# A change to a kernel

A Trainium2 kernel in Tile for eight cores. Each change is traced through the code before it is run; then its result is given, and at the end why.

## The inputs

From the reference program:

~~~python
kernel_name = 'mk_seq_preln_d1_jaxref_r8_dd3721'
_drawn_inputs = setup_float32
def setup_float32(seed: int=0):
    np.random.seed(seed)
    _w = jnp.asarray
    def _L0_attn_setup():
        import jax, jax.numpy as jnp
        import numpy as np
        B, L, D_IN, D_OUT, H, WIN = (1, 256, 128, 128, 16, 64)
        D_H = D_OUT // H
        key = jax.random.key(0)
        ks = jax.random.split(key, 5)
        s = 0.02
        return {'x': jax.random.normal(ks[0], (B, L, D_IN), dtype=jnp.float32), 'Wq': jax.random.normal(ks[1], (D_IN, D_OUT), dtype=jnp.float32) * s, 'Wk': jax.random.normal(ks[2], (D_IN, D_OUT), dtype=jnp.float32) * s, 'Wv': jax.random.normal(ks[3], (D_IN, D_OUT), dtype=jnp.float32) * s, 'Wo': jax.random.normal(ks[4], (D_OUT, D_IN), dtype=jnp.float32) * s}
    _L0_attn_in = _L0_attn_setup()
    def _L0_ffn_setup():
        import jax, jax.numpy as jnp
        import numpy as np
        TOP_K = 2
        CAPACITY_FACTOR = 1.0
        key = jax.random.key(0)
        ks = jax.random.split(key, 4)
        sl, bs, hs, ffn, E = (256, 8, 128, 512, 8)
        x = jax.random.normal(ks[0], (sl, bs, hs), dtype=jnp.float32)
        w_router = jax.random.normal(ks[1], (hs, E), dtype=jnp.float32) * 0.02
        w1 = jax.random.normal(ks[2], (E, hs, ffn), dtype=jnp.float32) * 0.02
        w2 = jax.random.normal(ks[3], (E, ffn, hs), dtype=jnp.float32) * 0.02
        bias = jnp.zeros((1, 1, hs), dtype=jnp.float32)
        return {'x': x, 'w_router': w_router, 'w1': w1, 'w2': w2, 'bias': bias}
    _L0_ffn_in = _L0_ffn_setup()
    _d = {'L0_attn_x': _L0_attn_in['x'], 'L0_attn_Wq': _L0_attn_in['Wq'], 'L0_attn_Wk': _L0_attn_in['Wk'], 'L0_attn_Wv': _L0_attn_in['Wv'], 'L0_attn_Wo': _L0_attn_in['Wo'], 'L0_ffn_w_router': _L0_ffn_in['w_router'], 'L0_ffn_w1': _L0_ffn_in['w1'], 'L0_ffn_w2': _L0_ffn_in['w2'], 'L0_ffn_bias': _L0_ffn_in['bias']}
    _x0 = _d['L0_attn_x']
    _d['L0_attn_x'] = jax.random.normal(jax.random.fold_in(jax.random.key(0), 1), (8, 1024, 128), dtype=_x0.dtype)
    del _x0
    return _d
def setup_float32(seed=0):
    import zlib
    import numpy as np
    out = dict(_drawn_inputs(seed))
    spreads = {'L0_ffn_bias': (0.0, 0.1)}
    factors = {'L0_attn_Wq': 8.0,
     'L0_attn_Wk': 8.0,
     'L0_attn_Wv': 8.0,
     'L0_attn_Wo': 7.971,
     'L0_ffn_w_router': 5.303,
     'L0_ffn_w1': 4.756,
     'L0_ffn_w2': 4.689}
    for name, (base, spread) in spreads.items():
        noise = np.random.default_rng([zlib.crc32(name.encode()), seed]).standard_normal(out[name].shape)
        drawn = base * np.exp(spread * noise) if base else spread * noise
        out[name] = jnp.asarray(drawn.astype(out[name].dtype))
    for name, factor in factors.items():
        out[name] = (out[name] * factor).astype(out[name].dtype)
    return out
def setup_inputs():
    return {k: jnp.asarray(v).astype(jnp.bfloat16) for k, v in setup_float32(0).items()}
~~~

## The kernel

This version passes the check below. Parts that the changes do not touch are left out, as marked.

~~~python
import ml_dtypes
import numpy as np
import concourse.bass as bass
from concourse import mybir
F32 = mybir.dt.float32
BF16 = mybir.dt.bfloat16
F16 = mybir.dt.float16
ALU = mybir.AluOpType
AF = mybir.ActivationFunctionType
AX = mybir.AxisListType
CORES = ("core_a", "core_b", "hbm")
SSCALE = 2.0**-16
def input_shard_spec():
    return {"L0_attn_x": (CORES, None, None)}
def _consts():
    p = np.arange(128)
    s = p // 32
    i = p % 32
    ident = np.eye(128)
    selT = (i[:, None] == i[None, :]).astype(np.float32)
    c = np.arange(96)
    age = c[None, :] - i[:, None]
    tri = np.where((age >= 0) & (age < 64), 0.0, -30000.0)
    tri4 = np.tile(tri, (1, 4))
    hm = np.repeat(((p // 8) % 4)[:, None] == np.arange(4)[None, :], 32, axis=1)
    vm = np.repeat(s[:, None] == np.arange(4)[None, :], 8, axis=1)
    ca = np.concatenate([ident, selT, tri4, hm, vm], 1).astype(np.float16)
    iota = np.tile((1000 + np.arange(128))[None, :], (128, 1))
    lstrict = (p[:, None] < p[None, :]).astype(np.float32)
    cb = np.concatenate([lstrict, iota], 1).astype(np.float16)
    tb = np.tile(-1e-6 * np.arange(8), (128, 2))
    cf = tb.astype(np.float32)
    sones = (((np.arange(32) // 8)[None, :] == s[:, None]) * SSCALE).astype(ml_dtypes.bfloat16)
    lt = np.repeat((np.arange(8)[None, :] < np.arange(8)[:, None]), 8, axis=1)
    j = np.arange(192)
    ok = (j[None, :] > p[:, None]) & (j[None, :] <= p[:, None] + 64)
    fm = np.where(np.stack([ok & (j[None, :] >= 64), ok] + [ok] * 6), 0.0, -1.0)
    fm = fm.reshape(4, 2, 128, 192).transpose(0, 2, 1, 3).reshape(4, 128, 384)
    return ca, cb, cf, sones, lt.astype(np.float32), fm.astype(np.float32)
def kernel(tc, ins, outs):
    nc = tc.nc
    x, out = ins["L0_attn_x"], outs[0]
    pid = nc.sync.partition_id()
    ca_d, cb_d, cf_d, so_d, lt_d, fm_d = [nc.inline_tensor(a, name=f"cst{k}") for k, a in enumerate(_consts())]
    Q = range(4)
    ET = mybir.EngineType
    with (
        tc.tile_pool(name="w", bufs=1) as wp,
        tc.tile_pool(name="act", bufs=1) as ap,
        tc.tile_pool(name="tmp", bufs=2) as tp,
        tc.tile_pool(name="psb", bufs=2, space=bass.MemoryType.PSUM) as pb,
        tc.tile_pool(name="psa", bufs=2, space=bass.MemoryType.PSUM) as pa,
        tc.tile_pool(name="pss", bufs=2, space=bass.MemoryType.PSUM) as pss,
    ):
        big = lambda: pb.tile([128, 2, 512], F32, name="big")
        accb = lambda: pa.tile([128, 512], F32, name="accb")
        sm = lambda: pss.tile([128, 512], F32, name="sm")
        sm16 = lambda: pss.tile([128, 1024], F16, name="sm16", tag="sm")
        xv = x[0].rearrange("(q p c) d -> p q c d", q=4, c=2)
        xsa = ap.tile([128, 4, 2, 128], BF16, name="xs")
        xs = [xsa[:, q] for q in Q]
        ca = wp.tile([128, 800], F16, name="ca")
        cf = wp.tile([128, 16], F32, name="cf")
        cb = wp.tile([128, 256], F16, name="cb")
        sones = wp.tile([128, 32], BF16, name="sones")
        wqkv = [wp.tile([128, 128], BF16, name=f"wqkv{k}") for k in range(4)]
        wr = wp.tile([128, 8], BF16, name="wr")
        bias = wp.tile([128, 128], BF16, name="bias")
        lt = wp.tile([128, 64], F32, name="lt")
        w1 = wp.tile([128, 8, 512], BF16, name="w1")
        w2 = wp.tile([128, 8, 4, 128], BF16, name="w2")
        nc.sync.dma_start(out=xs[0], in_=xv[:, 0])
        nc.scalar.dma_start(out=ca[:, 0:128], in_=ca_d[:, 0:128])
        nc.sync.dma_start(out=xs[1], in_=xv[:, 1])
        nc.scalar.dma_start(out=wqkv[0][:], in_=ins["L0_attn_Wq"][:, :])
        nc.sync.dma_start(out=wqkv[1][:], in_=ins["L0_attn_Wk"][:, :])
        nc.scalar.preload_act_table_set("natural_log_exp_and_others")
        nc.sync.dma_start(out=wqkv[2][:], in_=ins["L0_attn_Wv"][:, :])
        nc.sync.dma_start(out=ca[:, 128:800], in_=ca_d[:, 128:800])
        nc.sync.dma_start(out=xs[2], in_=xv[:, 2])
        nc.sync.dma_start(out=xs[3], in_=xv[:, 3])
        nc.sync.dma_start(out=sones[:], in_=so_d[:, :])
        nc.sync.dma_start(out=wqkv[3][:], in_=ins["L0_attn_Wo"][:, :])
        nc.sync.dma_start(out=wr[:], in_=ins["L0_ffn_w_router"][:, :])
        nc.sync.dma_start(out=cf[:], in_=cf_d[:, :])
        nc.sync.dma_start(out=cb[:], in_=cb_d[:, :])
        nc.sync.dma_start(out=bias[:], in_=ins["L0_ffn_bias"][0].broadcast_to([128, 128]))
        nc.sync.dma_start(out=lt[:], in_=lt_d[bass.ds(pid, 1), :].broadcast_to([128, 64]))
        for e2 in range(2):
            es = slice(4 * e2, 4 * e2 + 4)
            nc.sync.dma_start(out=w1[:, es], in_=ins["L0_ffn_w1"][es].rearrange("e h f -> h e f"))
        for e2 in range(2):
            es = slice(4 * e2, 4 * e2 + 4)
            nc.sync.dma_start(out=w2[:, es], in_=ins["L0_ffn_w2"][es].rearrange("e (f c) h -> f e c h", c=4))
        ident, selT, tri4 = ca[:, 0:128], ca[:, 128:256], ca[:, 256:640]
        hm = ca[:, 640:768].rearrange("p (s i) -> p s i", s=4)
        vm = ca[:, 768:800].rearrange("p (s d) -> p s d", s=4)
        lstrict, iota = cb[:, 0:128], [cb[:, 128:192], cb[:, 192:256]]
        ones = wp.tile([128, 128], F16, name="ones")
        mhalf = wp.tile([128, 2], F32, name="mhalf")
        nc.gpsimd.memset(mhalf[:], -0.5)
        eps = wp.tile([128, 1], F32, name="eps")
        nc.vector.memset(eps[:], 1e-5)
        nc.vector.memset(ones[:], 1.0)
        def bn(src):
            st = tp.tile([128, 2, 6], F32, name="st", bufs=4)
            mv = tp.tile([128, 2, 2], F32, name="mv", bufs=8)
            for c in range(2):
                nc.vector.bn_stats(out=st[:, c], in_=src[:, c])
            for c in range(2):
                nc.vector.bn_aggr(out=mv[:, c], in_=st[:, c])
            return mv
        def rstd_act(mv):
            r = tp.tile([128, 2], F32, name="rstd", bufs=8)
            nc.scalar.activation(r[:], mv[:, :, 1], AF.Ln, bias=eps[:])
            nc.scalar.activation(r[:], r[:], AF.Exp, scale=-0.5)
            return r
        def rstd_pool(mv):
            r = tp.tile([128, 2], F32, name="rstd", bufs=8)
            nc.gpsimd.tensor_scalar(out=r[:], in0=mv[:, :, 1], scalar1=1e-5, scalar2=None, op0=ALU.add)
            nc.gpsimd.tensor_tensor(out=r[:], in0=r[:], in1=mhalf[:], op=ALU.pow)
            return r
        def normalize(src, dst, mv, r):
            for c in range(2):
                nc.vector.tensor_scalar(
                    out=dst[:, c], in0=src[:, c], scalar1=mv[:, c, 0:1], scalar2=r[:, c : c + 1],
                    op0=ALU.subtract, op1=ALU.mult,
                )
        qT = [ap.tile([128, 320], F16, name=f"qT{q}") for q in Q]
        kx = [ap.tile([128, 8, 4, 32], F16, name=f"kx{q}") for q in Q]
        vx = [ap.tile([128, 8, 4, 4, 8], F16, name=f"vx{q}") for q in Q]
        kT = [ap.tile([128, 256], F16, name=f"kT{q}") for q in Q]
        vc = [ap.tile([128, 8, 4, 8], F16, name=f"vc{q}") for q in Q]
        xnT = [ap.tile([128, 256], F16, name=f"xnT{q}") for q in Q]
        nc.gpsimd.memset(qT[3][:, 256:320], 0.0)
        S = {}
        zr = wp.tile([128, 512], F16, name="zr")
# ... lines 138 to 141 left out
        def h_bn(q):
            S["mv", q] = bn(xs[q])
        def h_rs(q):
            S["r", q] = rstd_act(S["mv", q])
        def h_norm(q):
            xn = tp.tile([128, 2, 128], F16, name="xn", bufs=3)
            normalize(xs[q], xn, S["mv", q], S["r", q])
            S["xn", q] = xn
        def h_T(q):
            ps = sm16()
            for c in range(2):
                nc.tensor.transpose(ps[:, c * 128 : (c + 1) * 128], S["xn", q][:, c], ident)
            S["hps", q] = ps
        def h_xt(q):
            nc.vector.tensor_copy(
                out=xnT[q][:].rearrange("p (t c) -> p c t", c=2),
                in_=S["hps", q][:, 0:256].rearrange("p (c t) -> p c t", c=2),
            )
        def h_qk(q):
            ps = sm()
            S["qk", q] = ps
            nc.tensor.matmul(ps[:, 0:256], wqkv[0][:], xnT[q][:], start=True, stop=True)
            nc.tensor.matmul(ps[:, 256:512], wqkv[1][:], xnT[q][:], start=True, stop=True)
        def h_cp(q):
            ps = S["qk", q]
            nc.scalar.copy(kT[q][:], ps[:, 256:512])
            nc.scalar.copy(qT[q][:, 0:256], ps[:, 0:256])
            if q:
                nc.gpsimd.tensor_copy(out=qT[q - 1][:, 256:320], in_=qT[q][:, 0:64])
        def h_kx(q, lo=0, n=8):
            sh = [128, n, 4, 32]
            nc.vector.tensor_tensor(
                out=kx[q][:, lo : lo + n],
                in0=kT[q][:].rearrange("p (b i) -> p b i", i=32)[:, lo : lo + n].unsqueeze(2).broadcast_to(sh),
                in1=hm.unsqueeze(1).broadcast_to(sh), op=ALU.mult,
            )
        def h_v(q):
            ps = sm()
            for b in range(8):
                for s in range(4):
                    nc.tensor.matmul(
                        ps[32 * s : 32 * s + 32, 32 * b : 32 * b + 32], xnT[q][:, 32 * b : 32 * b + 32],
                        wqkv[2][:].rearrange("p (g s d) -> p g s d", g=4, s=4)[:, :, s], start=True, stop=True,
                    )
            S["v", q] = ps
        def h_vc(q, dve=False):
            ps = S["v", q]
            if dve:
                nc.vector.tensor_copy(out=vc[q][:].rearrange("p b g d -> p (b g d)"), in_=ps[:, 0:256])
            else:
                nc.scalar.copy(vc[q][:].rearrange("p b g d -> p (b g d)"), ps[:, 0:256])
        def h_vx(q):
            sh = [128, 32, 4, 8]
            nc.vector.tensor_tensor(
                out=vx[q][:].rearrange("p b g s d -> p (b g) s d"),
                in0=vc[q][:].rearrange("p b g d -> p (b g) d").unsqueeze(2).broadcast_to(sh),
                in1=vm.unsqueeze(1).broadcast_to(sh), op=ALU.mult,
            )
# ... lines 200 to 203 left out
        def sc(G, gp):
            q, u = divmod(G, 2)
            ps = big()
            S["sc", G, gp] = ps
            for gg in range(2):
                r = quads[2 * gp + gg]
                nc.tensor.matmul(
                    ps[:, gg, 0:384].rearrange("p (j k c) -> p j k c", j=4, k=3)[:, :, 0:3:2],
                    selT[r], tri2[r], start=True, stop=False, skip_group_check=True,
                )
            for j in range(4):
                b = 4 * u + j
                for gg in range(2):
                    r = quads[2 * gp + gg]
                    nc.tensor.matmul(
                        ps[:, gg, j * 96 : (j + 1) * 96], kx[q][r, b].rearrange("p s i -> p (s i)"),
                        qT[q][r, b * 32 : b * 32 + 96], start=False, stop=True, skip_group_check=True,
                    )
        def ex_(G, gp):
            P = tp.tile([128, 2, 384], BF16, name="P", bufs=6)
            nc.scalar.activation(P[:], S["sc", G, gp][:, :, 0:384], AF.Exp, scale=8.0**-0.5)
            S["P", G, gp] = P
        def pv(G):
            q, u = divmod(G, 2)
            Ps = [S["P", G, 0], S["P", G, 1]]
            if G == 0:
                acc[0] = accb()
            if u == 1 and q < 3:
                acc[q + 1] = accb()
            for j in range(4):
                b = 4 * u + j
                gb = 8 * q + b
                for qq in (q, q + 1):
                    lo, hi = max(32 * gb, 256 * qq), min(32 * gb + 96, 256 * qq + 256)
                    if lo >= hi or qq > 3:
                        continue
                    for k in range(2):
                        for g in range(4):
                            lhsT = vx[q][:, b, g].rearrange("p s d -> p (s d)") if k == 0 else sones[:]
                            oo = k * 256 - 256 * qq
                            nc.tensor.matmul(
                                acc[qq][quads[g], lo + oo : hi + oo], lhsT,
                                Ps[g // 2][:, g % 2, j * 96 + lo - 32 * gb : j * 96 + hi - 32 * gb],
                                start=(first[qq] < 4), stop=False, skip_group_check=True,
                            )
                            first[qq] += 1
        def warm(q, n):
            for k in range(n):
                nc.tensor.matmul(acc[q][:], zr[:, 0:128], zr[:], start=False, stop=False, skip_group_check=True)
        x2a = ap.tile([128, 4, 2, 128], F32, name="x2")
        xfa = ap.tile([128, 4, 2, 128], F16, name="xf")
        qva = ap.tile([128, 64, 2], F16, name="qv")
        x2, xf = [x2a[:, q] for q in Q], [xfa[:, q] for q in Q]
        sel = ap.tile([128, 4, 2, 8], F16, name="sel")
        lg = ap.tile([128, 4, 2, 8], F32, name="lg")
        m8 = ap.tile([128, 4, 2, 8], F32, name="m8")
        OHa = ap.tile([128, 4, 2, 8, 64], F16, name="OH")
        OH = [OHa[:, q] for q in Q]
        def p_ls(q):
            ls = tp.tile([128, 256], F32, name="ls", bufs=3)
            S["ls", q] = ls
            nc.scalar.activation(ls[:], acc[q][:, 256:512], AF.Ln)
            nc.scalar.activation(ls[:], ls[:], AF.Exp, scale=-1.0)
        def p_ctx(q):
            ls = S["ls", q]
            ctx = ap.tile([128, 256], F16, name=f"ctx{q}")
            nc.vector.scalar_tensor_tensor(
                out=ctx[:], in0=acc[q][:, 0:256], scalar=SSCALE, in1=ls[:], op0=ALU.mult, op1=ALU.mult
            )
            S["ctx", q] = ctx
        okr = ap.tile([128, 4, 256], F16, name="okr")
        bad = ap.tile([128, 1], mybir.dt.int32, name="bad")
        def p_chk(q):
            pr = tp.tile([128, 256], F32, name="pr")
            nc.vector.scalar_tensor_tensor(
                out=pr[:], in0=S["ls", q][:], scalar=2.0**60, in1=acc[q][:, 256:512], op0=ALU.min, op1=ALU.mult
            )
            nc.gpsimd.tensor_scalar(out=pr[:], in0=pr[:], scalar1=1.0, scalar2=None, op0=ALU.subtract)
            nc.gpsimd.tensor_tensor(out=pr[:], in0=pr[:], in1=pr[:], op=ALU.mult)
            nc.gpsimd.tensor_scalar(out=okr[:, q], in0=pr[:], scalar1=0.0025, scalar2=None, op0=ALU.is_le)
        def r_ok():
            ps = sm()
            for q in Q:
                nc.tensor.matmul(ps[:, 0:256], ones[:], okr[:, q], start=(q == 0), stop=(q == 3))
            nc.vector.tensor_reduce(out=bad[:], in_=ps[:, 0:256], axis=AX.X, op=ALU.min)
        def r_bad(redo):
            rv = nc.values_load(bad[0:1, 0:1], min_val=0, max_val=512)
            with tc.If(rv < 512):
                t1 = lambda n, shape, dt=F16: tp.tile([128, *shape], dt, name="bd" + n, bufs=1)
                B = big()
                qa, ka, na = t1("qa", [1024]), t1("ka", [1088]), t1("na", [1088])
                qq, kq, nq = t1("qq", [256]), t1("kq", [320]), t1("nq", [320])
                km, fm, v = t1("km", [4, 320]), t1("fm", [2, 192], F32), t1("v", [2, 128])
                sc_, mx, E = t1("sc", [4, 192], F32), t1("mx", [4], F32), t1("E", [4, 192])
                su, PT, cx, cT = t1("su", [4], F32), t1("PT", [2, 512]), t1("cx", [128]), t1("cT", [256])
                xsq, x2q, xfq, xfT = t1("xs", [2, 128]), t1("x2", [2, 128], F32), t1("xf", [2, 128]), t1("xT", [256])
                st, mv, r = t1("st", [2, 6], F32), t1("mv", [2, 2], F32), t1("r", [2], F32)
                lgq, mq, sq, qq2 = t1("lg", [16], F32), t1("m8", [16], F32), t1("se", [16]), t1("q2", [16, 2])
                tr = B[:, 1].bitcast(F16)
                with tc.For_i(0, 1):
                    nc.vector.memset(ka[:, 0:64], 0.0)
                    nc.vector.memset(na[:, 0:64], 0.0)
                    for q in Q:
                        nc.vector.tensor_copy(out=qa[:, 256 * q : 256 * q + 256], in_=qT[q][:, 0:256])
                        nc.vector.tensor_copy(out=ka[:, 256 * q + 64 : 256 * q + 320], in_=kT[q][:])
                        nc.vector.tensor_copy(out=na[:, 256 * q + 64 : 256 * q + 320], in_=xnT[q][:])
                with tc.For_i(0, 4) as q:
                    nc.sync.dma_start(out=fm[:].rearrange("p c j -> p (c j)"), in_=fm_d[bass.ds(q, 1)].rearrange("a p j -> (a p) j"))
                    nc.vector.tensor_copy(out=qq[:], in_=qa[:, bass.ds(q * 256, 256)])
                    nc.vector.tensor_copy(out=kq[:], in_=ka[:, bass.ds(q * 256, 320)])
                    nc.vector.tensor_copy(out=nq[:], in_=na[:, bass.ds(q * 256, 320)])
                    nc.vector.tensor_copy(out=xsq[:], in_=xsa[:, bass.ds(q, 1)].rearrange("p a c d -> p (a c) d"))
                    nc.vector.tensor_tensor(
                        out=km[:], in0=kq[:].unsqueeze(1).broadcast_to([128, 4, 320]),
                        in1=hm[:, :, 0:1].broadcast_to([128, 4, 320]), op=ALU.mult,
                    )
                    for c in range(2):
                        k0 = 128 * c
                        nc.tensor.matmul(B[:, 0, 0:128], nq[:, k0 : k0 + 128], wqkv[2][:], start=True, stop=True)
                        nc.tensor.matmul(B[0:64, 1, 0:128], nq[:, k0 + 128 : k0 + 192], wqkv[2][:], start=True, stop=True)
                        nc.vector.tensor_copy(out=v[:, 0], in_=B[:, 0, 0:128])
                        nc.vector.tensor_copy(out=v[0:64, 1], in_=B[0:64, 1, 0:128])
                        for g in range(4):
                            gs = slice(32 * g, 32 * g + 32)
                            for a in range(2):
                                nc.tensor.matmul(
                                    B[:, a, 0:384].rearrange("p (s j) -> p s j", s=2), qq[gs, k0 : k0 + 128],
                                    km[gs, 2 * a : 2 * a + 2, k0 : k0 + 192], start=True, stop=True,
                                )
                            for a in range(2):
                                nc.vector.scalar_tensor_tensor(
                                    out=sc_[:, 2 * a : 2 * a + 2], in0=fm[:, c].unsqueeze(1).broadcast_to([128, 2, 192]),
                                    scalar=1e30, in1=B[:, a, 0:384].rearrange("p (s j) -> p s j", s=2),
                                    op0=ALU.mult, op1=ALU.add,
                                )
                            nc.vector.tensor_reduce(out=mx[:], in_=sc_[:], axis=AX.X, op=ALU.max)
                            nc.vector.tensor_tensor(
                                out=sc_[:], in0=sc_[:], in1=mx[:].unsqueeze(2).broadcast_to([128, 4, 192]),
                                op=ALU.subtract,
                            )
                            nc.scalar.activation(sc_[:], sc_[:], AF.Exp, scale=8.0**-0.5)
                            nc.vector.tensor_reduce(out=su[:], in_=sc_[:], axis=AX.X, op=ALU.add)
                            nc.vector.reciprocal(out=su[:], in_=su[:])
                            nc.vector.tensor_tensor(
                                out=E[:], in0=sc_[:], in1=su[:].unsqueeze(2).broadcast_to([128, 4, 192]), op=ALU.mult
                            )
                            for s in range(4):
                                nc.tensor.transpose(tr[:, 128 * s : 128 * s + 128], E[:, s, 0:128], ident)
                                nc.tensor.transpose(tr[0:64, 512 + 128 * s : 640 + 128 * s], E[:, s, 128:192], ident)
                            nc.vector.tensor_copy(out=PT[:, 0], in_=tr[:, 0:512])
                            nc.vector.tensor_copy(out=PT[0:64, 1], in_=tr[0:64, 512:1024])
                            for s in range(4):
                                hs = slice(32 * g + 8 * s, 32 * g + 8 * s + 8)
                                ss = slice(128 * s, 128 * s + 128)
                                nc.tensor.matmul(
                                    B[:, 0, 8 * s : 8 * s + 8], PT[:, 0, ss], v[:, 0, hs], start=True, stop=False
                                )
                                nc.tensor.matmul(
                                    B[:, 0, 8 * s : 8 * s + 8], PT[0:64, 1, ss], v[0:64, 1, hs], start=False, stop=True
                                )
                            nc.vector.tensor_copy(out=cx[:, 32 * g : 32 * g + 32], in_=B[:, 0, 0:32])
                        nc.tensor.transpose(tr[:, 0:128], cx[:], ident)
                        nc.vector.tensor_copy(out=cT[:, k0 : k0 + 128], in_=tr[:, 0:128])
                    for c in range(2):
                        nc.tensor.matmul(
                            B[:, 0, c * 128 : c * 128 + 128], cT[:].rearrange("p (t c) -> p c t", c=2)[:, c], wqkv[3][:],
                            start=True, stop=True,
                        )
                    nc.vector.tensor_tensor(
                        out=x2q[:], in0=B[:, 0, 0:256].rearrange("p (c d) -> p c d", c=2), in1=xsq[:], op=ALU.add
                    )
                    for c in range(2):
# ... lines 376 to 378 left out
                    nc.scalar.activation(r[:], mv[:, :, 1], AF.Ln, bias=eps[:])
                    nc.scalar.activation(r[:], r[:], AF.Exp, scale=-0.5)
                    normalize(x2q, xfq, mv, r)
                    nc.vector.tensor_copy(out=xfa[:, bass.ds(q, 1)].rearrange("p a c d -> p (a c) d"), in_=xfq[:])
                    nc.vector.tensor_tensor(
                        out=x2a[:, bass.ds(q, 1)].rearrange("p a c d -> p (a c) d"), in0=x2q[:],
                        in1=bias[:].unsqueeze(1).broadcast_to([128, 2, 128]), op=ALU.add,
                    )
                    for c in range(2):
                        nc.tensor.transpose(tr[:, 128 * c : 128 * c + 128], xfq[:, c], ident)
                    nc.vector.tensor_copy(out=xfT[:], in_=tr[:, 0:256])
                    for c in range(2):
                        nc.tensor.matmul(
# ... lines 392 to 420 left out
        def p_wo(q):
            ps = sm()
            S["pps", q] = ps
            for c in range(2):
                nc.tensor.matmul(
                    ps[:, c * 128 : c * 128 + 128], S["ctx", q][:].rearrange("p (t c) -> p c t", c=2)[:, c], wqkv[3][:],
                    start=True, stop=True,
                )
        def p_res(q):
            ps = S["pps", q]
            nc.vector.tensor_tensor(
                out=x2[q], in0=ps[:, 0:256].rearrange("p (c d) -> p c d", c=2), in1=xs[q], op=ALU.add
            )
            S["mv2", q] = bn(x2[q])
            S["r2", q] = rstd_pool(S["mv2", q])
        def p_norm(q):
            normalize(x2[q], xf[q], S["mv2", q], S["r2", q])
            nc.gpsimd.tensor_tensor(
                out=x2[q], in0=x2[q], in1=bias[:].unsqueeze(1).broadcast_to([128, 2, 128]), op=ALU.add
            )
        def p_T(q):
            xt_ps = S["pps", q][:, 256:384].bitcast(F16)
            for c in range(2):
                nc.tensor.transpose(xt_ps[:, c * 128 : (c + 1) * 128], xf[q][:, c], ident)
        def p_xf(q):
            ps = S["pps", q]
            xfT = tp.tile([128, 256], F16, name="xfT")
            S["xfT", q] = xfT
            nc.vector.tensor_copy(out=xfT[:], in_=ps[:, 256:384].bitcast(F16))
        def p_lg(q):
            ps = S["pps", q]
            xfT = S["xfT", q]
            for c in range(2):
                nc.tensor.matmul(
                    ps[:, 384 + c * 8 : 392 + c * 8], xfT[:, c * 128 : (c + 1) * 128], wr[:], start=True, stop=True
                )
        def p_rt(q):
            ps = S["pps", q]
            nc.vector.tensor_tensor(
                out=lg[:, q], in0=ps[:, 384:400].rearrange("p (c e) -> p c e", c=2),
                in1=cf[:].rearrange("p (c e) -> p c e", c=2), op=ALU.add,
            )
            for c in range(2):
                nc.vector.max(out=m8[:, q, c], in_=lg[:, q, c])
            nc.vector.tensor_tensor(
                out=sel[:, q], in0=lg[:, q], in1=m8[:, q, :, 1:2].broadcast_to([128, 2, 8]), op=ALU.is_ge
            )
        def p_rk(q):
            ps = S["pps", q]
            nc.tensor.matmul(
                ps[:, 448:464], lstrict, sel[:, q].rearrange("p c e -> p (c e)"), start=True, stop=True
            )
        def p_qv(q):
            ps = S["pps", q]
            qv = qva[:, 16 * q : 16 * q + 16]
            nc.vector.scalar_tensor_tensor(
                out=qv, in0=sel[:, q].rearrange("p c e -> p (c e)").unsqueeze(2).broadcast_to([128, 16, 2]), scalar=1000.0, in1=ps[:, 448:464].unsqueeze(2).broadcast_to([128, 16, 2]),
                op0=ALU.mult, op1=ALU.add,
            )
        def p_oh(q, eng=None):
            qv = qva[:, 16 * q : 16 * q + 16]
            (eng or nc.vector).tensor_tensor(
                out=OH[q].rearrange("p c e (j k) -> p (c e) j k", k=2), in0=qv.unsqueeze(2).broadcast_to([128, 16, 32, 2]),
                in1=iota[0].rearrange("p (j k) -> p j k", k=2).unsqueeze(1).broadcast_to([128, 16, 32, 2]), op=ALU.is_equal,
            )
        W16 = ap.tile([128, 64, 2], F16, name="W16")
        ct = ap.tile([128, 8], F32, name="ct")
        ovf = ap.tile([128, 5], mybir.dt.int32, name="ovf")
        cts = ap.tile([128, 8, 8], F32, name="cts")
        rks = ap.tile([128, 64], F32, name="rks")
        ex = ap.tile([128, 8, 8], F32, name="rex")
        def r_cnt():
            cps = sm()
            S["cps"] = cps
            nc.tensor.matmul(cps[:, 0:64], ones[:], sel[:].rearrange("p q c e -> p (q c e)"), start=True, stop=True)
        def r_send(cc, recv):
            cps = S["cps"]
            nc.vector.tensor_reduce(
                out=ct[:], in_=cps[:, 0:64].rearrange("p (a e) -> p e a", e=8), axis=AX.X, op=ALU.add
            )
            S["inc"] = cc.remote_dma_broadcast_einops(cts[:], ct[:], remote_sem=recv, repeat="R p f -> S p R f")
        def r_flag():
            nc.vector.tensor_reduce(
                out=ovf[:, 0:4], in_=S["cps"][:, 0:64].rearrange("p (q a) -> p q a", q=4), axis=AX.X, op=ALU.max
            )
            nc.vector.tensor_reduce(out=ovf[:, 4:5], in_=S["cps"][:, 0:64], axis=AX.X, op=ALU.max)
        def r_over():
            rv = nc.values_load(ovf[0:1, 4:5], min_val=0, max_val=128)
            with tc.If(rv > 64):
                op = lambda n, *shape: tp.tile([128, *shape], F16, name="ov" + n, bufs=1)
                B = big()
                oh, ow, xg, wt = op("h", 2, 8, 64), op("w", 2, 8, 64), op("x", 8, 2, 64), op("t", 8, 128)
                h = tp.tile([128, 8, 4, 128], BF16, name="ovg", bufs=1)
# ... lines 514 to 582 left out
        def r_soft():
            l3 = lg[:].rearrange("p q c e -> p (q c) e")
            m3 = m8[:].rearrange("p q c e -> p (q c) e")
            d = tp.tile([128, 8, 8], F32, name="rd")
            nc.vector.tensor_tensor(out=d[:], in0=l3, in1=m3[:, :, 0:1].broadcast_to([128, 8, 8]), op=ALU.subtract)
            t = tp.tile([128, 8, 8], F32, name="rt")
# ... lines 589 to 592 left out
            se = tp.tile([128, 8], F32, name="se")
# ... lines 594 to 598 left out
        def r_valid(cc, recv):
            cc.wait_inc(recv, S["inc"], acquire=[cts[:]])
            cm = tp.tile([128, 8, 8], F32, name="cm")
            nc.vector.tensor_tensor(out=cm[:], in0=cts[:], in1=lt[:].rearrange("p (a b) -> p a b", a=8), op=ALU.mult)
            base = tp.tile([128, 8], F32, name="base")
            nc.vector.tensor_reduce(out=base[:], in_=cm[:].rearrange("p r e -> p e r"), axis=AX.X, op=ALU.add)
            rk = tp.tile([128, 8, 8], F32, name="rk")
# ... lines 606 to 613 left out
        mine = [ap.tile([128, 256], BF16, name=f"mine{q}") for q in Q]
        every = [ap.tile([128, 8, 256], BF16, name=f"every{q}") for q in Q]
        def f_gather(q, ps=None):
            if ps is None:
                S["xg", q] = tp.tile([128, 8, 2, 64], F16, name="xg")
                ps = big()
            S["gps", q] = ps
            for c in range(2):
                nc.tensor.matmul(
                    ps[:, c], xf[q][:, c], OH[q][:, c].rearrange("p e j -> p (e j)"), start=True, stop=True
                )
        def f_xg(q, ps=None):
            ps, xg = S["gps", q], S["xg", q]
            nc.scalar.copy(xg[:].rearrange("p e c j -> p c e j"), ps[:].rearrange("p c (e j) -> p c e j", e=8))
        def f_up(q, e2, ps=None):
            if ps is None:
                ps = big()
                S["h", q, e2] = tp.tile([128, 2, 4, 128], BF16, name="hT", bufs=12)
            for ee in range(2):
                e = 2 * e2 + ee
                for f in range(4):
                    nc.tensor.matmul(
                        ps[:, ee, f * 128 : f * 128 + 128], w1[:, e].rearrange("p (f c) -> p c f", c=4)[:, f],
                        S["xg", q][:, e].rearrange("p c j -> p (c j)"), start=True, stop=True,
                    )
            h = S["h", q, e2]
            nc.scalar.activation(h[:].rearrange("p a f s -> p a (f s)"), ps[:], AF.Gelu_apprx_tanh)
        def f_ow(q):
            ow = tp.tile([128, 2, 8, 64], F16, name="ow")
            S["ow", q] = ow
            nc.vector.tensor_tensor(
                out=ow[:].rearrange("p c e (j k) -> p (c e) j k", k=2),
                in0=OH[q].rearrange("p c e (j k) -> p (c e) j k", k=2),
                in1=W16[:, 16 * q : 16 * q + 16].unsqueeze(2).broadcast_to([128, 16, 32, 2]), op=ALU.mult,
            )
        def f_oht(q):
            tps = sm16()
            S["tps", q] = tps
            for e in range(8):
                for c in range(2):
                    nc.tensor.transpose(
                        tps[64 * c : 64 * c + 64, 128 * e : 128 * e + 128], S["ow", q][:, c, e], ident
                    )
        def f_ohc(q):
            OHT = tp.tile([128, 8, 128], F16, name="OHT")
            nc.vector.tensor_copy(out=OHT[:].rearrange("p e t -> p (e t)"), in_=S["tps", q][:])
            S["OHT", q] = OHT
        def f_down(q, e2, ps=None):
            if e2 % 2 == 0 and ps is None:
                S["y", q, e2 // 2] = accb()
            yv = S["y", q, e2 // 2][:].rearrange("p (e d) -> p e d", e=4)
            for ee in range(2):
                e = 2 * e2 + ee
                for f in range(4):
                    nc.tensor.matmul(
                        yv[:, e % 4], S["h", q, e2][:, ee, f], w2[:, e, f], start=(f == 0), stop=(f == 3)
                    )
        def f_ys(q, e4):
            if e4 == 0:
                S["ys", q] = tp.tile([128, 8, 128], F16, name="ys", bufs=3)
            nc.vector.tensor_copy(
                out=S["ys", q][:, 4 * e4 : 4 * e4 + 4], in_=S["y", q, e4][:].rearrange("p (e d) -> p e d", e=4)
            )
        def f_comb(q):
            ops = big()
            S["ops", q] = ops
            for e in range(8):
                for c in range(2):
                    nc.tensor.matmul(
                        ops[:, c, 0:128], S["OHT", q][64 * c : 64 * c + 64, e], S["ys", q][64 * c : 64 * c + 64, e],
                        start=(e == 0), stop=(e == 7),
                    )
        def f_out(q):
            ops = S["ops", q]
            nc.vector.tensor_tensor(
                out=mine[q][:].rearrange("p (c d) -> p c d", c=2), in0=ops[:, :, 0:128], in1=x2[q], op=ALU.add
            )
        def ship(q, cc, sem):
            inc = cc.remote_dma_broadcast_einops(every[q][:], mine[q][:], remote_sem=sem, repeat="R p f -> S p R f")
            cc.wait_inc(sem, inc, acquire=[every[q][:]])
            nc.sync.dma_start(
                out=out[:, 256 * q : 256 * q + 256, :].rearrange("r (p c) d -> p r (c d)", c=2), in_=every[q][:]
            )
        with tc.collective(
            replica_groups=[list(range(8))], shared_outs=[cts[:]] + [e[:] for e in every], sems=5
        ) as cc, tc.manual_schedule(engines={ET.PE, ET.Activation, ET.DVE}):
# ... lines 700 to 754 left out
            h_cp(3)
            h_vc(2, True)
            ex_(3, 0)
            ex_(3, 1)
# ... lines 759 to 761 left out
            h_v(3)
            h_vc(3, True)
            sc(4, 0)
            p_ls(0)
            p_ctx(0)
            p_chk(0)
# ... lines 768 to 778 left out
            p_chk(1)
# ... lines 780 to 785 left out
            p_T(0)
# ... lines 787 to 797 left out
            p_qv(0)
# ... lines 799 to 803 left out
            p_chk(2)
# ... lines 805 to 820 left out
            p_ctx(3)
            p_chk(3)
# ... lines 823 to 836 left out
            p_T(3)
# ... lines 838 to 840 left out
            p_lg(3)
# ... lines 842 to 844 left out
            r_ok()
# ... lines 846 to 921 left out
~~~

## The check

Each version is built for the chip and then run in the instruction-level simulator with its race detector on. The run must end, and the outputs must be finite and agree with the reference within bounds. A version can fail by a data race, a semaphore race, a deadlock, NaN or inf, wrong values, a read of memory that it has not written, or a refusal by the build. The simulator fills memory that was never written with NaN and refuses most reads of bytes that still belong to an earlier tile. Tile gives a tile its slot at its first write; tiles of one tag take their slots in the order in which the code first writes them, while other ready work may be reordered; a deadlock over slots is found when the kernel is built.

## Change 1, to the kernel above

~~~diff
--- before.py
+++ after.py
@@ -24,7 +24,8 @@
     tri4 = np.tile(tri, (1, 4))
     hm = np.repeat(((p // 8) % 4)[:, None] == np.arange(4)[None, :], 32, axis=1)
     vm = np.repeat(s[:, None] == np.arange(4)[None, :], 8, axis=1)
-    ca = np.concatenate([ident, selT, tri4, hm, vm], 1).astype(np.float16)
+    hmx = (p // 8)[:, None] == np.arange(16)[None, :]
+    ca = np.concatenate([ident, selT, tri4, hm, vm, hmx], 1).astype(np.float16)
     iota = np.tile((1000 + np.arange(128))[None, :], (128, 1))
     lstrict = (p[:, None] < p[None, :]).astype(np.float32)
     cb = np.concatenate([lstrict, iota], 1).astype(np.float16)
@@ -35,7 +36,6 @@
     j = np.arange(192)
     ok = (j[None, :] > p[:, None]) & (j[None, :] <= p[:, None] + 64)
     fm = np.where(np.stack([ok & (j[None, :] >= 64), ok] + [ok] * 6), 0.0, -1.0)
-    fm = fm.reshape(4, 2, 128, 192).transpose(0, 2, 1, 3).reshape(4, 128, 384)
     return ca, cb, cf, sones, lt.astype(np.float32), fm.astype(np.float32)
 def kernel(tc, ins, outs):
     nc = tc.nc
@@ -59,7 +59,7 @@
         xv = x[0].rearrange("(q p c) d -> p q c d", q=4, c=2)
         xsa = ap.tile([128, 4, 2, 128], BF16, name="xs")
         xs = [xsa[:, q] for q in Q]
-        ca = wp.tile([128, 800], F16, name="ca")
+        ca = wp.tile([128, 816], F16, name="ca")
         cf = wp.tile([128, 16], F32, name="cf")
         cb = wp.tile([128, 256], F16, name="cb")
         sones = wp.tile([128, 32], BF16, name="sones")
@@ -76,7 +76,7 @@
         nc.sync.dma_start(out=wqkv[1][:], in_=ins["L0_attn_Wk"][:, :])
         nc.scalar.preload_act_table_set("natural_log_exp_and_others")
         nc.sync.dma_start(out=wqkv[2][:], in_=ins["L0_attn_Wv"][:, :])
-        nc.sync.dma_start(out=ca[:, 128:800], in_=ca_d[:, 128:800])
+        nc.sync.dma_start(out=ca[:, 128:816], in_=ca_d[:, 128:816])
         nc.sync.dma_start(out=xs[2], in_=xv[:, 2])
         nc.sync.dma_start(out=xs[3], in_=xv[:, 3])
         nc.sync.dma_start(out=sones[:], in_=so_d[:, :])
@@ -94,6 +94,7 @@
             nc.sync.dma_start(out=w2[:, es], in_=ins["L0_ffn_w2"][es].rearrange("e (f c) h -> f e c h", c=4))
         ident, selT, tri4 = ca[:, 0:128], ca[:, 128:256], ca[:, 256:640]
         hm = ca[:, 640:768].rearrange("p (s i) -> p s i", s=4)
+        hmx = ca[:, 800:816]
         vm = ca[:, 768:800].rearrange("p (s d) -> p s d", s=4)
         lstrict, iota = cb[:, 0:128], [cb[:, 128:192], cb[:, 192:256]]
         ones = wp.tile([128, 128], F16, name="ones")
@@ -273,11 +274,14 @@
             S["ctx", q] = ctx
         okr = ap.tile([128, 4, 256], F16, name="okr")
         bad = ap.tile([128, 1], mybir.dt.int32, name="bad")
-        def p_chk(q):
-            pr = tp.tile([128, 256], F32, name="pr")
+        def p_pr(q):
+            pr = tp.tile([128, 256], F32, name="pr", bufs=4)
+            S["pr", q] = pr
             nc.vector.scalar_tensor_tensor(
                 out=pr[:], in0=S["ls", q][:], scalar=2.0**60, in1=acc[q][:, 256:512], op0=ALU.min, op1=ALU.mult
             )
+        def p_chk(q):
+            pr = S["pr", q]
             nc.gpsimd.tensor_scalar(out=pr[:], in0=pr[:], scalar1=1.0, scalar2=None, op0=ALU.subtract)
             nc.gpsimd.tensor_tensor(out=pr[:], in0=pr[:], in1=pr[:], op=ALU.mult)
             nc.gpsimd.tensor_scalar(out=okr[:, q], in0=pr[:], scalar1=0.0025, scalar2=None, op0=ALU.is_le)
@@ -292,10 +296,11 @@
                 t1 = lambda n, shape, dt=F16: tp.tile([128, *shape], dt, name="bd" + n, bufs=1)
                 B = big()
                 qa, ka, na = t1("qa", [1024]), t1("ka", [1088]), t1("na", [1088])
-                qq, kq, nq = t1("qq", [256]), t1("kq", [320]), t1("nq", [320])
-                km, fm, v = t1("km", [4, 320]), t1("fm", [2, 192], F32), t1("v", [2, 128])
+                qq, kq, nq = t1("qq", [128]), t1("kq", [192]), t1("nq", [192])
+                km, fm, v, v4 = t1("km", [4, 192]), t1("fm", [192], F32), t1("v", [2, 128]), t1("v4", [2, 32])
                 sc_, mx, E = t1("sc", [4, 192], F32), t1("mx", [4], F32), t1("E", [4, 192])
-                su, PT, cx, cT = t1("su", [4], F32), t1("PT", [2, 512]), t1("cx", [128]), t1("cT", [256])
+                su, PT, cx = t1("su", [4], F32), t1("PT", [2, 512]), t1("cx", [128])
+                cA, cT, hg = t1("cA", [1024]), t1("cT", [256]), t1("hg", [4])
                 xsq, x2q, xfq, xfT = t1("xs", [2, 128]), t1("x2", [2, 128], F32), t1("xf", [2, 128]), t1("xT", [256])
                 st, mv, r = t1("st", [2, 6], F32), t1("mv", [2, 2], F32), t1("r", [2], F32)
                 lgq, mq, sq, qq2 = t1("lg", [16], F32), t1("m8", [16], F32), t1("se", [16]), t1("q2", [16, 2])
@@ -307,63 +312,59 @@
                         nc.vector.tensor_copy(out=qa[:, 256 * q : 256 * q + 256], in_=qT[q][:, 0:256])
                         nc.vector.tensor_copy(out=ka[:, 256 * q + 64 : 256 * q + 320], in_=kT[q][:])
                         nc.vector.tensor_copy(out=na[:, 256 * q + 64 : 256 * q + 320], in_=xnT[q][:])
+                with tc.For_i(0, 8) as j:
+                    nc.sync.dma_start(out=fm[:], in_=fm_d[bass.ds(j, 1)].rearrange("a p j -> (a p) j"))
+                    nc.vector.tensor_copy(out=qq[:], in_=qa[:, bass.ds(j * 128, 128)])
+                    nc.vector.tensor_copy(out=kq[:], in_=ka[:, bass.ds(j * 128, 192)])
+                    nc.vector.tensor_copy(out=nq[:], in_=na[:, bass.ds(j * 128, 192)])
+                    nc.tensor.matmul(B[:, 0, 0:128], nq[:, 0:128], wqkv[2][:], start=True, stop=True)
+                    nc.tensor.matmul(B[0:64, 1, 0:128], nq[:, 128:192], wqkv[2][:], start=True, stop=True)
+                    nc.vector.tensor_copy(out=v[:, 0], in_=B[:, 0, 0:128])
+                    nc.vector.tensor_copy(out=v[0:64, 1], in_=B[0:64, 1, 0:128])
+                    with tc.For_i(0, 4) as g:
+                        nc.vector.tensor_copy(out=hg[:], in_=hmx[:, bass.ds(g * 4, 4)])
+                        nc.vector.tensor_copy(out=v4[:, 0], in_=v[:, 0, bass.ds(g * 32, 32)])
+                        nc.vector.tensor_copy(out=v4[0:64, 1], in_=v[0:64, 1, bass.ds(g * 32, 32)])
+                        nc.vector.tensor_tensor(
+                            out=km[:], in0=kq[:].unsqueeze(1).broadcast_to([128, 4, 192]),
+                            in1=hg[:].unsqueeze(2).broadcast_to([128, 4, 192]), op=ALU.mult,
+                        )
+                        for a in range(2):
+                            nc.tensor.matmul(
+                                B[:, a, 0:384].rearrange("p (s j) -> p s j", s=2), qq[:], km[:, 2 * a : 2 * a + 2],
+                                start=True, stop=True,
+                            )
+                        for a in range(2):
+                            nc.vector.scalar_tensor_tensor(
+                                out=sc_[:, 2 * a : 2 * a + 2], in0=fm[:].unsqueeze(1).broadcast_to([128, 2, 192]),
+                                scalar=1e30, in1=B[:, a, 0:384].rearrange("p (s j) -> p s j", s=2),
+                                op0=ALU.mult, op1=ALU.add,
+                            )
+                        nc.vector.tensor_reduce(out=mx[:], in_=sc_[:], axis=AX.X, op=ALU.max)
+                        nc.vector.tensor_tensor(
+                            out=sc_[:], in0=sc_[:], in1=mx[:].unsqueeze(2).broadcast_to([128, 4, 192]), op=ALU.subtract
+                        )
+                        nc.scalar.activation(sc_[:], sc_[:], AF.Exp, scale=8.0**-0.5)
+                        nc.vector.tensor_reduce(out=su[:], in_=sc_[:], axis=AX.X, op=ALU.add)
+                        nc.vector.reciprocal(out=su[:], in_=su[:])
+                        nc.vector.tensor_tensor(
+                            out=E[:], in0=sc_[:], in1=su[:].unsqueeze(2).broadcast_to([128, 4, 192]), op=ALU.mult
+                        )
+                        for s in range(4):
+                            nc.tensor.transpose(tr[:, 128 * s : 128 * s + 128], E[:, s, 0:128], ident)
+                            nc.tensor.transpose(tr[0:64, 512 + 128 * s : 640 + 128 * s], E[:, s, 128:192], ident)
+                        nc.vector.tensor_copy(out=PT[:, 0], in_=tr[:, 0:512])
+                        nc.vector.tensor_copy(out=PT[0:64, 1], in_=tr[0:64, 512:1024])
+                        for s in range(4):
+                            hs, ss = slice(8 * s, 8 * s + 8), slice(128 * s, 128 * s + 128)
+                            nc.tensor.matmul(B[:, 0, hs], PT[:, 0, ss], v4[:, 0, hs], start=True, stop=False)
+                            nc.tensor.matmul(B[:, 0, hs], PT[0:64, 1, ss], v4[0:64, 1, hs], start=False, stop=True)
+                        nc.vector.tensor_copy(out=cx[:, bass.ds(g * 32, 32)], in_=B[:, 0, 0:32])
+                    nc.tensor.transpose(tr[:, 0:128], cx[:], ident)
+                    nc.vector.tensor_copy(out=cA[:, bass.ds(j * 128, 128)], in_=tr[:, 0:128])
                 with tc.For_i(0, 4) as q:
-                    nc.sync.dma_start(out=fm[:].rearrange("p c j -> p (c j)"), in_=fm_d[bass.ds(q, 1)].rearrange("a p j -> (a p) j"))
-                    nc.vector.tensor_copy(out=qq[:], in_=qa[:, bass.ds(q * 256, 256)])
-                    nc.vector.tensor_copy(out=kq[:], in_=ka[:, bass.ds(q * 256, 320)])
-                    nc.vector.tensor_copy(out=nq[:], in_=na[:, bass.ds(q * 256, 320)])
+                    nc.vector.tensor_copy(out=cT[:], in_=cA[:, bass.ds(q * 256, 256)])
                     nc.vector.tensor_copy(out=xsq[:], in_=xsa[:, bass.ds(q, 1)].rearrange("p a c d -> p (a c) d"))
-                    nc.vector.tensor_tensor(
-                        out=km[:], in0=kq[:].unsqueeze(1).broadcast_to([128, 4, 320]),
-                        in1=hm[:, :, 0:1].broadcast_to([128, 4, 320]), op=ALU.mult,
-                    )
-                    for c in range(2):
-                        k0 = 128 * c
-                        nc.tensor.matmul(B[:, 0, 0:128], nq[:, k0 : k0 + 128], wqkv[2][:], start=True, stop=True)
-                        nc.tensor.matmul(B[0:64, 1, 0:128], nq[:, k0 + 128 : k0 + 192], wqkv[2][:], start=True, stop=True)
-                        nc.vector.tensor_copy(out=v[:, 0], in_=B[:, 0, 0:128])
-                        nc.vector.tensor_copy(out=v[0:64, 1], in_=B[0:64, 1, 0:128])
-                        for g in range(4):
-                            gs = slice(32 * g, 32 * g + 32)
-                            for a in range(2):
-                                nc.tensor.matmul(
-                                    B[:, a, 0:384].rearrange("p (s j) -> p s j", s=2), qq[gs, k0 : k0 + 128],
-                                    km[gs, 2 * a : 2 * a + 2, k0 : k0 + 192], start=True, stop=True,
-                                )
-                            for a in range(2):
-                                nc.vector.scalar_tensor_tensor(
-                                    out=sc_[:, 2 * a : 2 * a + 2], in0=fm[:, c].unsqueeze(1).broadcast_to([128, 2, 192]),
-                                    scalar=1e30, in1=B[:, a, 0:384].rearrange("p (s j) -> p s j", s=2),
-                                    op0=ALU.mult, op1=ALU.add,
-                                )
-                            nc.vector.tensor_reduce(out=mx[:], in_=sc_[:], axis=AX.X, op=ALU.max)
-                            nc.vector.tensor_tensor(
-                                out=sc_[:], in0=sc_[:], in1=mx[:].unsqueeze(2).broadcast_to([128, 4, 192]),
-                                op=ALU.subtract,
-                            )
-                            nc.scalar.activation(sc_[:], sc_[:], AF.Exp, scale=8.0**-0.5)
-                            nc.vector.tensor_reduce(out=su[:], in_=sc_[:], axis=AX.X, op=ALU.add)
-                            nc.vector.reciprocal(out=su[:], in_=su[:])
-                            nc.vector.tensor_tensor(
-                                out=E[:], in0=sc_[:], in1=su[:].unsqueeze(2).broadcast_to([128, 4, 192]), op=ALU.mult
-                            )
-                            for s in range(4):
-                                nc.tensor.transpose(tr[:, 128 * s : 128 * s + 128], E[:, s, 0:128], ident)
-                                nc.tensor.transpose(tr[0:64, 512 + 128 * s : 640 + 128 * s], E[:, s, 128:192], ident)
-                            nc.vector.tensor_copy(out=PT[:, 0], in_=tr[:, 0:512])
-                            nc.vector.tensor_copy(out=PT[0:64, 1], in_=tr[0:64, 512:1024])
-                            for s in range(4):
-                                hs = slice(32 * g + 8 * s, 32 * g + 8 * s + 8)
-                                ss = slice(128 * s, 128 * s + 128)
-                                nc.tensor.matmul(
-                                    B[:, 0, 8 * s : 8 * s + 8], PT[:, 0, ss], v[:, 0, hs], start=True, stop=False
-                                )
-                                nc.tensor.matmul(
-                                    B[:, 0, 8 * s : 8 * s + 8], PT[0:64, 1, ss], v[0:64, 1, hs], start=False, stop=True
-                                )
-                            nc.vector.tensor_copy(out=cx[:, 32 * g : 32 * g + 32], in_=B[:, 0, 0:32])
-                        nc.tensor.transpose(tr[:, 0:128], cx[:], ident)
-                        nc.vector.tensor_copy(out=cT[:, k0 : k0 + 128], in_=tr[:, 0:128])
                     for c in range(2):
                         nc.tensor.matmul(
                             B[:, 0, c * 128 : c * 128 + 128], cT[:].rearrange("p (t c) -> p c t", c=2)[:, c], wqkv[3][:],
@@ -764,7 +765,7 @@
             sc(4, 0)
             p_ls(0)
             p_ctx(0)
-            p_chk(0)
+            p_pr(0)
             ex_(4, 0)
             sc(4, 1)
             ex_(4, 1)
@@ -776,13 +777,14 @@
             warm(2, 1)
             p_ls(1)
             p_ctx(1)
-            p_chk(1)
+            p_pr(1)
             ex_(5, 0)
             sc(5, 1)
             ex_(5, 1)
             pv(4)
             p_wo(1)
             p_norm(0)
+            p_chk(0)
             p_T(0)
             p_xf(0)
             p_res(1)
@@ -795,13 +797,14 @@
             pv(5)
             p_rk(0)
             p_norm(1)
+            p_chk(1)
             p_qv(0)
             sc(7, 0)
             p_T(1)
             p_ls(2)
             p_oh(0)
             p_ctx(2)
-            p_chk(2)
+            p_pr(2)
             ex_(7, 0)
             sc(7, 1)
             ex_(7, 1)
@@ -818,8 +821,9 @@
             p_ls(3)
             nc.scalar.preload_act_table_set("gelu_apprx_tanh_and_others")
             p_norm(2)
+            p_chk(2)
             p_ctx(3)
-            p_chk(3)
+            p_pr(3)
             p_qv(1)
             f_up(0, 0)
             p_T(2)
@@ -834,15 +838,16 @@
             f_xg(1)
             f_up(0, 1)
             p_norm(3)
+            p_chk(3)
             p_T(3)
             p_qv(2)
             f_down(0, 0)
             p_xf(3)
+            r_ok()
             p_lg(3)
             f_up(0, 2)
             p_rt(3)
             f_down(0, 1)
-            r_ok()
             r_bad([(f_gather, 0), (f_xg, 0), (f_up, 0, 0), (f_gather, 1), (f_xg, 1), (f_up, 0, 1), (f_down, 0, 0), (f_up, 0, 2), (f_down, 0, 1)])
             r_cnt()
             p_rk(3)
~~~

### Trace

1. The diff, in order.
 - `_consts`: `hmx` [128,16] is appended to `ca`; `fm` keeps its stacked shape [8,128,192].
 - `ca` tile 800 to 816 columns; the DMA covers `ca[:, 128:816]`; new view `hmx = ca[:, 800:816]`.
 - `p_chk` splits into `p_pr` (VectorE, tag `pr`, now `bufs=4`) and `p_chk` (GpSimd, writes `okr[:, q]`).
 - `r_bad`: smaller `qq`, `kq`, `nq`, `km`, `fm`; new `v4`, `cA`, `hg`; the loop over q with Python loops over c and g becomes `For_i(0, 8) as j` with a nested `For_i(0, 4) as g`, then `For_i(0, 4) as q` for the projection. `B` banks 0 and 1 are used.
 - Schedule: `p_pr(q)` takes the place of `p_chk(q)`; `p_chk(q)` follows `p_norm(q)`; `r_ok()` moves from after `f_down(0, 1)` to before `p_lg(3)`.

2. Constant widths. 128 + 128 + 384 + 128 + 32 + 16 = 816, so the source and tile agree. `hm` stays at 640:768, `vm` at 768:800, and `hmx` at 800:816 is the last block. `(p // 8)[:, None] == np.arange(16)` gives 128 by 16, exact in fp16. `ca_d[:, 128:816]` writes the bytes before `hg` is copied from them, and Tile tracks that read.

3. `fm_d` shape. `np.stack([...] + [ok] * 6)` has 8 entries of [128,192]. `fm_d[bass.ds(j, 1)].rearrange("a p j -> (a p) j")` gives [128,192], the shape of `fm[:]`. Formerly block c of q was stacked entry 2q+c; now j is that index. j=0 has the extra `j >= 64` mask and j=7 is plain `ok`. Same masks.

4. Is each `pr` complete and unshared? `p_pr(0..3)` write four tiles of tag `pr` with four slots, so no write waits for an earlier `p_chk`. The first write is VectorE's: one PSUM input, `acc[q][:, 256:512]`, and one SBUF input, `ls`. `p_chk(q)` looks up `S["pr", q]`, set by `p_pr(q)` earlier in the text for every q: `p_pr(0)` precedes `p_norm(0)`, `p_pr(1)` precedes `p_norm(1)`, `p_pr(2)` comes before `ex_(7, 0)` and so before `p_norm(2)`, and `p_pr(3)` before `p_norm(3)`. The GpSimd ops touch only SBUF, as the Trainium skill's PSUM page requires. `acc` and `ls` are read last at the same VectorE position as before, so their slot release is unmoved.

5. The first `tensor_scalar` and the `tensor_tensor` work in place on one `pr` in a chain; the `is_le` op reads `pr` and writes `okr[:, q]`. Could the GpSimd chain run ahead of VectorE? Tile records the read after write on the tile and emits the semaphore. Each chain step reads the partitions that its own Q7 core wrote; a dependence is tracked there as well.

6. `r_ok` and the slots of tag `sm`, two slots. At its new place `pps` of 3 is live (until `p_qv(3)`) and `pps` of 2 occupied the other slot. The final reader of `pps` 2 is `p_qv(2)`, printed before `f_down(0, 0)`, hence before `r_ok()`. Between the new and old positions stand `p_lg(3)`, `f_up(0, 2)`, `p_rt(3)`, `f_down(0, 1)`: `f_up` takes `big`, `f_down` of e2=1 reuses `S["y", 0, 0]`, the others use `pps`. None takes `sm`, so the order of tiles within the tag is identical.

7. Does the earlier `r_ok` close a wait cycle? TensorE at `r_ok` needs `okr[:, 0..3]`. The last comes from GpSimd `p_chk(3)`, which needs `p_pr(3)` on VectorE, above `p_qv(1)`. GpSimd may have the `p_norm(3)` add before it, which needs VectorE `normalize` of 3, and that needs `rstd_pool`. None of these needs TensorE work after `r_ok`. VectorE before the reduce has `p_xf(3)`, waiting on `p_T(3)`, issued on TensorE before `r_ok`. The reduce then waits on the four matmuls, and `p_rt(3)` waits on `p_lg(3)`, which follows them. No loop closes. The group is `start=(q == 0)` to `stop=(q == 3)` in its own bank, contiguous on TensorE. `bad` is read later by `values_load`.

8. Redo path, slices. First trip j=0: `qa[0:128]`, `ka[0:192]`, `na[0:192]`. Middle trip j=3: 384:512 and 384:576. Last trip j=7: 896:1024 and 896:1088, inside 1024 and 1088. The old base 256q + k0 equals 128j. The copies into `qa`, `ka`, `na` are in the unchanged first loop, and `ka[:, 0:64]` is zeroed.

9. Does the wider contraction change scores? Formerly K was partitions 32g to 32g+31 with `hm` picking 8 of them. Now `hg = hmx[:, 4g:4g+4]`, column s one where p//8 = 4g+s, i.e. p from 32g+8s to 32g+8s+7. `km` is zero elsewhere, so the K=128 sum has the same eight products plus zeros. g=0 selects columns 0:4; g=3 selects 12:16. The N is 2 × 192 = 384 fp32, one bank.

10. Values. `v4[:, 0]` and `v4[0:64, 1]` take columns 32g to 32g+31 of `v`; the matmuls read `v4[:, 0, hs]` and `v4[0:64, 1, hs]` with hs inside 0:32. Rows 64 to 127 of `v4[:, 1]` are unwritten but never read; the same holds for rows 64 to 127 of `PT[:, 1]`. `E` rows are fully written.

11. Bank use inside the g trip: scores in banks 0 and 1, read into `sc_`; then `tr` (bank 1) receives the transposes, copied to `PT`; then context in `B[:, 0, 0:32]`. Each 8-column group opens and closes before the next `start=True`, so the cleared bits of the PSUM page's zero region hurt no open group. The `cx` copy ends the trip before the next score matmul writes bank 0; Tile orders it, and the loop's back edge is a full barrier.

12. `cx[:, bass.ds(g * 32, 32)]` on trips 0 to 3 fills 0:128, then the transpose reads all of it. `cA[:, bass.ds(j * 128, 128)]` fills 1024 columns over eight trips; `cT` reads 256q to 256q+255, up to 1024. Is a run-time destination slice legal? The unchanged `xfa[:, bass.ds(q, 1)]` write has that form, on VectorE into SBUF. A nested `For_i` costs registers; only j, g and products of them are held here. The Trainium skill does not say how many registers are free.

13. Other remaining readers. `cT[...]` as stationary for `wqkv[3]` is the same layout, since halves c=0 and 1 of the old `cT` are blocks 2q and 2q+1 of `cA`. `xsq` is still loaded with q. Parts of `r_bad` after it are left out; nothing printed there uses `fm` or `k0`. VectorE's two-SBUF-input ops all start at partition 0.

14. Space: `pr` +2048, `cA` +2048, `v4` +128, `ca` +32 and `hg` a pad; against −1024 `km`, −768 `fm`, −768 for `qq`, `kq`, `nq`. Net under 2 KiB a partition; the total cannot be formed.

15. Weighing. Slots, order and indices all check. The riskiest new access is the nested-loop write `cx[:, bass.ds(g * 32, 32)]` followed by the transpose of `cx`, closed by four 32-column trips covering 128. The remaining doubt is the builder's treatment of nested loops inside `tc.If` and the small space growth. The forecast is a pass.

Verdict before the run: it passes the check (chance of passing: 86 in 100).

### Result

The version passed the check.

## Why change 1 passed

A near version deadlocked:

~~~text
concourse.bass_interp.DeadlockException: Deadlock detected!
Tile accb_700 (needed by I-725, InstMatmult from kernel.py::245) is waiting for a slot of tag 'accb' (without tag= or offset=, a tile's tag is its name) of pool 'psa' (bufs=2); all of that tag's slots are held by accb_412, accb_484.
If the tiles on a line above must be live at the same time, raise bufs= for their tag or give some of them another tag.
Core 0, ins I-726, InstMatmult from kernel.py::245 deadlocked waiting for instruction I-725, InstMatmult from kernel.py::245 to start in instruction I-726
[cut]
~~~

From that version to this one:

~~~diff
--- before.py
+++ after.py
@@ -275,9 +275,12 @@
         okr = ap.tile([128, 4, 256], F16, name="okr")
         bad = ap.tile([128, 1], mybir.dt.int32, name="bad")
-        def p_chk(q):
-            pr = tp.tile([128, 256], F32, name="pr")
+        def p_pr(q):
+            pr = tp.tile([128, 256], F32, name="pr", bufs=4)
+            S["pr", q] = pr
             nc.vector.scalar_tensor_tensor(
                 out=pr[:], in0=S["ls", q][:], scalar=2.0**60, in1=acc[q][:, 256:512], op0=ALU.min, op1=ALU.mult
             )
+        def p_chk(q):
+            pr = S["pr", q]
             nc.gpsimd.tensor_scalar(out=pr[:], in0=pr[:], scalar1=1.0, scalar2=None, op0=ALU.subtract)
             nc.gpsimd.tensor_tensor(out=pr[:], in0=pr[:], in1=pr[:], op=ALU.mult)
@@ -763,4 +766,5 @@
             p_ls(0)
             p_ctx(0)
+            p_pr(0)
             ex_(4, 0)
             sc(4, 1)
@@ -774,4 +778,5 @@
             p_ls(1)
             p_ctx(1)
+            p_pr(1)
             ex_(5, 0)
             sc(5, 1)
@@ -800,4 +805,5 @@
             p_oh(0)
             p_ctx(2)
+            p_pr(2)
             ex_(7, 0)
             sc(7, 1)
@@ -818,4 +824,5 @@
             p_chk(2)
             p_ctx(3)
+            p_pr(3)
             p_qv(1)
             f_up(0, 0)
~~~

The risk is the release of a PSUM slot. `accb` has two slots. In the near version the diff leaves `p_chk` whole, so its read of `acc[q][:, 256:512]` stood at the late `p_chk` places, after `p_norm(0)` for q = 0.

`warm(2, 1)` uses `acc[2]`, so pv(3), which creates it under `u == 1 and q < 3`, is called earlier. The waiting tile `accb_700` is likely `acc[2]`, and `accb_412` and `accb_484` likely `acc[0]` and `acc[1]`; the message names no list index.

In pv(3) the first matmul into `acc[2]` comes at gb = 14 (columns 448 to 544). It needs `acc[0]` freed by the late VectorE read. That read stands behind `p_ctx(1)`, which needs `p_ls(1)`, which reads `acc[1]`; gb = 15 still writes `acc[1]`, behind the blocked matmul. That closes a cycle under the fixed engine orders.

Here `p_pr(0)` follows `p_ctx(0)` directly, so `acc[0]` is released where the passing kernel released it. Only the SBUF tile `pr`, with `bufs=4`, waits for the late Pool work. The slot rule comes from the message and the code (`bufs=2`). The near version gives no program.

On a chip. No chip run of this version is shown, and a pass in the simulator leaves that open.

The trace in hindsight. The forecast was right. Step 4 decided it: `acc` and `ls` are "read last at the same VectorE position as before, so their slot release is unmoved", and four `pr` tiles have four slots. It did not work out the cycle that a later read would make. The result settles the builder's acceptance of nested loops inside `tc.If` and the space doubt of steps 12 and 14. Whether the redo arm ran is not printed, so its values in steps 8 to 12 rest on the reading alone. Steps 6, 7 and 13 touch left-out schedule and `r_bad` lines.

To carry over. When a check is moved later in a manually scheduled kernel, find its last read of each PSUM tile and see whether the next tile of that tag waits on it. Here the read had to stay early, with only the SBUF work moved.
